# A change to a kernel

A Trainium2 kernel in raw Bass. Each change is traced through the code before it is run; then its result is given, and at the end why.

## The inputs

The reference program's inputs, by name, type and shape:

~~~text
x: float32 [12500, 128]
src: int32 [200000]
dst: int32 [200000]
edge_weight1: float32 [200000, 1]
L0_gnn_W1: float32 [256, 256]
L0_gnn_b1: float32 [256]
L0_gnn_W2: float32 [512, 128]
L0_gnn_b2: float32 [128]
L1_gnn_W_in: float32 [128, 128]
L1_gnn_b_in: float32 [128]
L1_gnn_Wq: float32 [2, 128, 128]
L1_gnn_bq: float32 [2, 128]
L1_gnn_Wk: float32 [2, 128, 128]
L1_gnn_bk: float32 [2, 128]
L1_gnn_Wv: float32 [2, 128, 128]
L1_gnn_bv: float32 [2, 128]
L1_gnn_We: float32 [2, 1, 128]
L1_gnn_Wskip: float32 [2, 128, 128]
L1_gnn_bskip: float32 [2, 128]
L1_gnn_Wbeta: float32 [2, 384, 1]
L1_gnn_bn_gamma: float32 [2, 128]
L1_gnn_bn_beta: float32 [2, 128]
~~~

## The kernel

This version passes the check below. Parts that the changes do not touch are left out, as marked.

~~~python
from contextlib import ExitStack, contextmanager
import concourse.bass as bass
from concourse import mybir
ALU = mybir.AluOpType
ACT = mybir.ActivationFunctionType
# ... lines 6 to 11 stand in the diff
D = 128
HID = 256
HEADS = 4
C = D // HEADS
# ... lines 16 to 18 left out
NB = -(-N // P)
NP = NB * P
CH = 32
GR = 4
KG = CH // GR
STEPS = -(-(-(-E // P) + NB - 1) // (P)) * P
STEPS = STEPS if STEPS % (2 * CH) == 0 else STEPS + CH
NC_ = STEPS // CH
PAIRS = NC_ // 2
# ... lines 28 to 33 stand in the diff
QW = D + HEADS
AW = HEADS * (C + 2)
MW = D + 1
RING = 2 * CH
# ... lines 38 to 41 left out
GROUPS = TILES // GR
RG = RING // GR
SB = RG * GR
LAPS, REST = divmod(GROUPS, 2 * RG)
EARLY = 8
SUM_BANKS = 4
# ... lines 48 to 50 left out
class Chain:
    def __init__(self, eng, sem):
        self.eng, self.sem, self.base, self.n = eng, sem, 0, 0
    def link(self, ins):
        self.n += 1
        ins.then_inc(self.sem, 1)
        self.eng.wait_ge(self.sem, self.base + self.n)
    def mark(self, ins):
        self.n += 1
        ins.then_inc(self.sem, 1)
        return self.n
    def need(self, mark):
        self.eng.wait_ge(self.sem, self.base + mark)
# ... lines 64 to 72 left out
def room(nc, phase):
    with ExitStack() as ctx:
        def sb(name, shape, dt=F32):
            return ctx.enter_context(nc.sbuf_tensor(f"{phase}_{name}", shape, dt))
        def psum(name, shape):
            return ctx.enter_context(nc.psum_tensor(f"{phase}_{name}", shape, F32))
        sems = []
        def sem(name):
            sems.append(nc.alloc_semaphore(f"{phase}_{name}"))
            return sems[-1]
        yield sb, psum, sem
# ... lines 84 to 87 left out
def bc(ap, dim, shape):
    return ap.unsqueeze(dim).to_broadcast(shape)
def declare(nc, t, ctx):
    def dram(name, shape, dt=F32):
# ... lines 92 to 97 stand in the diff
    t.slot_d = dram("ring_place_of_step", [STEPS], I32)
    t.bank_d = dram("bank_of_step", [STEPS], I32)
    t.end_d = dram("last_step_group_of_block", [NB], I32)
    t.need_d = dram("tile_group_of_step", [STEPS], I32)
    t.last_d = dram("step_group_of_last_use", [STEPS], I32)
    t.step_d = dram("step_records", [STEPS, HK])
# ... lines 104 to 112 left out
    t.kv_d = dram("key_value", [NP, 2 * D])
# ... lines 114 to 122 left out
def declare_sums(nc, t, ctx):
    t.acc = ctx.enter_context(nc.sbuf_tensor("sums", [P, NB * AW], F32))
def setup_phase(nc, t, x, edge_rows, last_dst):
    with room(nc, "setup") as (sb, psum, sem):
# ... lines 127 to 146 left out
        endi = sb("endi", [P, 1], I32)
        endg = sb("endg", [P, 1], I32)
        tval = sb("tval", [SJ, P])
        tcap = sb("tcap", [SJ, P])
        tci = sb("tci", [SJ, P], I32)
        bi = sb("bi", [SJ, P], I32)
# ... lines 153 to 158 stand in the diff
        df = sb("df", [P, SJ, P])
        sf = sb("sf", [P, SJ, P])
        rel = sb("rel", [P, SJ, P])
# ... lines 162 to 169 left out
        both = sb("both", [P, SJ])
# ... lines 171 to 174 left out
        psR = psum("ps_rows", [P, 512])
# ... lines 176 to 179 left out
        rows_in = [sem(f"rows_in{n}") for n in range(len(HALVES))]
        dst_ready, pen_step, rel_ready, pen_ready, srec_ready, turned, copied, tables_out, chain_v = (
# ... lines 182 to 184 left out
        with nc.Block() as block:
            @block.sync
            def _(sp):
                with nc.allow_non_contiguous_dma("small tables"):
                    sp.dma_start(lastd[:, :], last_dst.partition_broadcast(P)).then_inc(last_in, 16)
                    sp.dma_start(lastr[:, :], last_dst.rearrange(by_row, p=P)).then_inc(last_in, 16)
                    norm.sync(sp)
                    sp.wait_ge(rows_ready, 1)
# ... lines 193 to 198 stand in the diff
                    places = t.place_d.rearrange("(j a) (b e) -> (a b) j e", a=P // CH, e=P)
                    for n, (lo, hi) in enumerate(HALVES):
                        sp.wait_ge(rel_ready, n + 1)
                        sp.dma_start(places[:, lo:hi, :], rel[:, lo:hi, :]).then_inc(tables_out, 16)
                        sp.wait_ge(pen_ready, n + 1)
                        sp.dma_start(t.pen_d.rearrange("(j p) w -> p j w", p=P)[:, lo:hi, :], pen[:, lo:hi, :]).then_inc(tables_out, 16)
                        sp.wait_ge(copied, hi)
                        sp.dma_start(t.edge_d[:, :, P * lo:P * hi], erec[:, :, P * lo:P * hi]).then_inc(tables_out, 16)
                        sp.dma_start(t.src_d[:, P * lo:P * hi], srec_i[:, P * lo:P * hi]).then_inc(tables_out, 16)
# ... lines 208 to 214 stand in the diff
                pool.iota(part[:, :], [[0, 1]], 0, 1, allow_small_or_imprecise_dtypes=True).then_inc(iotas, 1)
                pool.iota(hv[:, :], [[1, HEADS * CH]], 0, -CH, allow_small_or_imprecise_dtypes=True).then_inc(iotas, 1)
                pool.iota(sval[:, :], [[P, SJ]], 0, 1, allow_small_or_imprecise_dtypes=True).then_inc(iotas, 1)
                pool.iota(svalm[:, :], [[P, SJ]], -1, 1, allow_small_or_imprecise_dtypes=True).then_inc(iotas, 1)
                pool.iota(first[:, :], [[P, SJ]], 1 - NB, 0, allow_small_or_imprecise_dtypes=True).then_inc(iotas, 1)
# ... lines 220 to 224 left out
                for n, (lo, hi) in enumerate(HALVES):
                    for j in range(lo, hi):
                        pool.indirect_dma_start(rec[:, j, :], None, edge_rows,
                                                bass.IndirectOffsetOnAxis(ap=ti[:, j:j + 1], axis=0)).then_inc(rows_in[n], 16)
                for n, (lo, hi) in enumerate(HALVES):
                    part_of = [P, hi - lo, P]
                    pool.wait_ge(dst_ready, n + 1)
                    pool.tensor_tensor(pen[:, lo:hi, 1:P], df[:, lo:hi, 1:P], df[:, lo:hi, 0:P - 1], ALU.subtract).then_inc(pen_step, 1)
                    pool.tensor_tensor(pen[:, lo:hi, P + 1:2 * P + 1], df[:, lo:hi, :],
                                       df[:, lo:hi, 0:1].to_broadcast(part_of), ALU.subtract).then_inc(pen_step, 1)
                    pool.tensor_tensor(pen[:, lo:hi, 2 * P + 1:3 * P + 1], df[:, lo:hi, :],
                                       df[:, lo:hi, P - 1:P].to_broadcast(part_of), ALU.subtract).then_inc(pen_step, 1)
            @block.vector
            def _(dve):
# ... lines 239 to 252 left out
                def count(out, j, lo, hi, against, op):
# ... lines 254 to 261 left out
                dve.sem_inc(cols_ready, 1)
# ... lines 263 to 269 left out
                link(dve.tensor_copy(lastuse[:, :], finf[:, :]))
                link(dve.tensor_scalar(lastuse[:, :], lastuse[:, :], GR.bit_length() - 1, None, ALU.arith_shift_right))
                dve.wait_ge(rows_turned, 1)
# ... lines 273 to 278 stand in the diff
                dve.sem_inc(rows_ready, 1)
                link(dve.tensor_scalar(below[:, :], bfull[:, :], part[:, 0:1], 0.0, ALU.is_le, ALU.add, accum_out=upto[:, :]))
                link(dve.tensor_tensor(ended[:, :], upto[:, :], part[:, :], ALU.add))
# ... lines 282 to 284 left out
                def records(n):
# ... lines 286 to 290 left out
                    dve.sem_inc(dst_ready, 1)
# ... lines 292 to 297 left out
                    dve.sem_inc(rel_ready, 1)
# ... lines 299 to 331 left out
            def _(pe):
                pe.wait_ge(cols_ready, 1)
                pe.transpose(psR[0:SJ, 0:P], tf[:, :], t.ident[:, :])
                pe.transpose(psR[0:SJ, P:2 * P], bf[:, :], t.ident[:, :]).then_inc(rows_turned, 1)
# ... lines 336 to 344 left out
            def _(act):
# ... lines 346 to 351 left out
                act.sem_inc(norm.h_ready, 2)
# ... lines 353 to 376 left out
    last = NG // 2 - 1
# ... lines 378 to 384 left out
class Norm:
# ... lines 386 to 392 left out
    def moments(self, dve, chain, x, h):
# ... lines 394 to 396 left out
        dve.sem_inc(self.go_aggr, 1)
# ... lines 398 to 401 left out
    def coefficients(self, dve, chain, n, h):
# ... lines 403 to 405 left out
        dve.sem_inc(self.ln_ready, 1)
# ... lines 407 to 459 left out
class OwnHidden:
    def __init__(self, t, w1, b1, sb, psum, sem):
# ... lines 462 to 494 left out
    def load(self, act, turn):
        n, h, g = turn
        act.dma_start(self.hb[:, h, :, :], block_rows(self.t.h_d)[:, bass.ds(n * 2, 2), :]).then_inc(self.h_in[h], 16)
# ... lines 498 to 524 left out
class OwnOutput:
    def __init__(self, t, w2, b2, sb, psum, sem):
# ... lines 527 to 540 left out
    def tensor(self, pe, turn):
# ... lines 542 to 545 left out
        if not (isinstance(n, int) and n >= SPANS):
# ... lines 547 to 549 left out
            for j in range(2):
                at = self.ps[:, D * j:D * j + D]
# ... lines 552 to 555 left out
    def load(self, act, turn):
        n, h, g = turn
        act.dma_start(self.gb[:, h, :, :], self.t.g_d.rearrange("c p n -> p c n")[:, :, bass.ds(n * SPAN, SPAN)]).then_inc(self.g_in[h], 16)
    def scalar(self, act, turn):
# ... lines 560 to 563 left out
        if not (isinstance(n, int) and n >= SPANS):
# ... lines 565 to 571 left out
            act.dma_start(block_rows(self.t.r_d)[:, bass.ds(n * 2, 2), :], self.out[:, h, :, :]).then_inc(self.stored[h], 16)
# ... lines 573 to 575 left out
def sage_edges(nc, t, table, src_cols, tag, own, weight, bias):
    with room(nc, tag) as (sb, psum, sem):
        own = own(t, weight, bias, sb, psum, sem)
        msg = sb("msg", [P, RING * MW])
        sel = sb("sel", [P, RING, P])
        src = sb("src", [P, 2, SB], I32)
        rel = sb("rel", [P, STEPS])
        slot = sb("slot", [1, STEPS], I32)
        bank = sb("bank", [1, STEPS], I32)
        need = sb("need", [1, STEPS // EARLY], I32)
# ... lines 586 to 589 left out
        ones_set, rel_in, slot_in, need_in, ends_in, last_in, go_p = (
            sem(k) for k in ("ones_set", "rel_in", "slot_in", "need_in", "ends_in", "last_in", "go_p"))
        src_in = [sem(f"src_in{b}") for b in range(2)]
        gathered = [sem(f"gathered{k}") for k in range(RG)]
        place_free, tiles_in, away_ready, sel_built, sel_ready, sums_ready, bank_free, chain_v = (
            sem(k) for k in ("place_free", "tiles_in", "away_ready", "sel_built", "sel_ready", "sums_ready", "bank_free", "chain_v"))
        with nc.Block() as block:
            @block.sync
            def _(sp):
                def load_src(b, n):
                    sp.dma_start(src[:, b, :], src_cols[:, bass.ds(n * SB, SB)]).then_inc(src_in[b], 16)
# ... lines 601 to 603 left out
                def half_lap(half, first):
                    for k in range(RG):
                        landed(k, half)
                        if k >= BEHIND or not first:
                            last = sp.value_load(lastuse[0:1, bass.ds(half * RG + (k - BEHIND), 1)],
                                                 min_val=0, max_val=STEPS // GR - 1)
# ... lines 610 to 658 left out
            def _(act):
                def release(c, k):
                    top = act.value_load(newest[0:1, bass.ds(c * KG + k, 1)], min_val=0, max_val=NB - 1)
                    if k % (EARLY // GR) == 0:
                        tiles = act.value_load(need[0:1, bass.ds(c * (CH // EARLY) + k * GR // EARLY, 1)],
                                               min_val=0, max_val=GROUPS - 1)
# ... lines 665 to 678 left out
                def chunk(n, h, used):
                    for k in range(KG):
                        release(n, k)
                        build(n + 1, 1 - h, k, used)
# ... lines 683 to 721 left out
            def _(pe):
# ... lines 723 to 729 left out
                def chunk_sums(g, h):
                    c2 = g * 4 + 2 * h
                    for k in range(KG):
                        q = k // (KG // 2)
                        if k % (KG // 2) == 0:
                            at = loaded(places, slot, (c2 + q) * (CH // 2), RING - 1)
                            to = loaded(banks, bank, (c2 + q) * (CH // 2), SUM_BANKS - 1)
# ... lines 737 to 754 left out
def sage_dense(nc, t, w1, w2):
    with room(nc, "sage_dense") as (sb, psum, sem):
# ... lines 757 to 761 left out
        both = sb("both", [P, 2, GN])
# ... lines 763 to 773 left out
        with nc.Block() as block:
            @block.sync
            def _(sp):
                def load(n):
                    if n >= 2:
                        sp.wait_ge(both_ready, 2 * n - 2)
                    sp.dma_start(own[:, n % 2, :, :], nodes(t.u_d, n)).then_inc(own_in[n % 2], 16)
# ... lines 781 to 888 left out
    for lo, name in ((0, "q"), (QW, "k"), (QW + D, "v")):
# ... lines 890 to 899 left out
def output_project(nc, t, a):
    with room(nc, "output") as (sb, psum, sem):
# ... lines 902 to 918 left out
        half = sb("half", [P, 2, GB])
# ... lines 920 to 923 left out
        kv = sb("kv", [P, 2, GB, 2 * D])
# ... lines 925 to 941 left out
        with nc.Block() as block:
            @block.sync
            def _(sp):
                def load(n):
                    if n >= 3:
                        sp.wait_ge(z_ready, n - 2)
                        sp.wait_ge(exp_done, n - 2)
                    sp.dma_start(y[:, n % 3, :, :], block_rows(t.r_d)[:, n * GB:(n + 1) * GB, :]).then_inc(r_in[n % 3], 16)
# ... lines 950 to 956 left out
                for i in range(NG + 2):
# ... lines 958 to 966 left out
                    if 0 <= i - 2 < NG:
                        n = i - 2
                        sp.wait_ge(qkv_ready, 4 * n + 4)
                        sp.dma_start(block_rows(t.kv_d)[:, n * GB:(n + 1) * GB, :], kv[:, n % 2, :, :]).then_inc(kv_out[n % 2], 16)
# ... lines 971 to 976 left out
            def _(pool):
                chain = Chain(pool, chain_p)
                link = chain.link
                def mean(n):
                    pool.tensor_tensor(z_of(n), z_of(n), bc(per_block(t.inv, n), 2, [P, GB, D]), ALU.mult).then_inc(mean_ready, 1)
# ... lines 982 to 1004 left out
            def _(dve):
# ... lines 1006 to 1028 left out
                def take(n, part):
                    lo, hi = QUADS[part]
                    ps = psP[:, 2 * (part % 2):2 * (part % 2) + hi - lo, :]
                    rows = t.qreg[:, n * GB * QW:(n + 1) * GB * QW].rearrange("p (j w) -> p j w", w=QW)[:, lo:hi, :]
# ... lines 1033 to 1096 left out
            def _(act):
                def exponentials(n, lo, hi):
# ... lines 1099 to 1101 left out
                    for j in range(lo, hi):
                        at = n * GB + j
# ... lines 1104 to 1107 left out
                def apply(n):
# ... lines 1109 to 1111 left out
                    for j in range(GB):
                        at = n * GB + j
# ... lines 1114 to 1138 left out
                    if 0 <= i - 1 < NG:
                        enter(i - 1)
                act.wait_ge(exp_done, NG)
# ... lines 1142 to 1155 stand in the diff
        kv = sb("kv", [P, RING, 2 * D])
        sel = sb("sel", [P, SELG, GR, P])
        selT = sb("selT", [P, SELG, GR * P])
        place = sb("place", [P, 2, 2 * GR * P])
# ... lines 1160 to 1166 stand in the diff
        qwe = sb("qwe", [P, HEADS, CH])
        fwd = sb("fwd", [HR, P])
        run = sb("run", [HR, P])
        top = sb("top", [HR, P])
        below = sb("below", [HR, P])
        expo = sb("expo", [HR, P])
# ... lines 1173 to 1176 left out
        picked = sb("picked", [HR, 2, CH])
        side = sb("side", [HR, 2])
        newtop = sb("newtop", [HEADS, 1])
        drop = sb("drop", [HEADS, 1])
        fac = sb("fac", [HEADS, 1])
        facm = sb("facm", [HEADS, HEADS])
# ... lines 1183 to 1201 stand in the diff
            sem(k) for k in ("rows_ready", "ends_ready", "ends_summed", "sides_ready", "sides_spread", "drop_ready",
# ... lines 1203 to 1211 stand in the diff
            return kv[:, h * CH + k * GR:h * CH + k * GR + GR, :]
        with nc.Block() as block:
# ... lines 1214 to 1220 stand in the diff
                                 .partition_broadcast(P)).then_inc(place_in[q % 2], 16)
                for g in range(PAIRS):
                    for h in range(2):
                        c = g * 2 + h
                        sp.wait_ge(scored, c + 1)
                        sp.dma_start(src[:, h, :], t.src_d[:, bass.ds(c * CH, CH)]).then_inc(src_in[h], 16)
                        sp.wait_ge(wd_used, c + 1)
# ... lines 1228 to 1235 stand in the diff
                        places(c, h, g, 2)
                        sp.wait_ge(rel_used, c + 1)
                        sp.dma_start(rel[:, h, :], t.edge_d[:, 0, bass.ds(c * CH, CH)]).then_inc(rel_in[h], 16)
# ... lines 1239 to 1263 stand in the diff
                def multiply(a, k):
                    c, h, g = a
                    keys = slots(h, k)[:, :, 0:D].rearrange("p (b s) d -> p b s d", s=2)
                    dve.wait_ge(q_ready, KG * c + k + 1 + SELG)
                    dve.wait_ge(gathered[h * KG + k], 16 * GR * g + 16 * GR)
                    return mark(dve.tensor_tensor(keys, query(k)[:, :, :, 0:D], keys, ALU.mult))
# ... lines 1270 to 1274 left out
                def edge_term(a, k):
                    c, h, g = a
                    if k == 0:
                        dve.wait_ge(wd_in[h], 96 * g + 96)
                    w = wd[:, h, 0, k * GR:k * GR + GR].rearrange("p (b s) -> p b s", s=2)
                    dve.tensor_tensor(qwe[:, :, k * GR:k * GR + GR].rearrange("p h (b s) -> p b s h", s=2),
                                      query(k)[:, :, :, D:QW], bc(w, 3, [P, 2, 2, HEADS]), ALU.mult).then_inc(q_used, 1)
                def scores(a, k):
                    m = multiply(a, k)
                    edge_term(a, k)
                    need(m)
                    score_sum(a, k)
                def weigh(b, k):
                    c, h, g = b
# ... lines 1289 to 1305 stand in the diff
                    return mark(dve.tensor_tensor(values, values, bc(rescale[:, :], 2, [P, HEADS, C]), ALU.mult))
                def softmax(b, fill):
# ... lines 1308 to 1314 stand in the diff
                    dve.tensor_tensor(near, near, bc(wd[:, h, 1, :], 1, [P, HEADS, CH]), ALU.add).then_inc(scored, 1)
                    fill(0)
                    dve.wait_ge(rows_ready, c + 1)
                    m = mark(dve.tensor_tensor_scan(fwd[:, :], pen[:, h, 0:P], rows, -BIG, ALU.add, ALU.max))
                    need(m)
                    m = mark(dve.tensor_tensor_scan(run[:, ::-1], pen[:, h, P:0:-1], fwd[:, ::-1], -BIG, ALU.add, ALU.max))
# ... lines 1321 to 1333 left out
                    dve.tensor_tensor(sides[:, 1, :], fromright[:, 1:CH + 1], step[2], ALU.add).then_inc(sides_ready, 1)
                    need(m1)
                    m = mark(dve.tensor_tensor(newtop[:, :], fromright[:, 0:1], sides[:, 0, 0:1], ALU.max))
                    need(m)
                    m = mark(dve.tensor_tensor(drop[:, :], fromleft[:, 0:1], newtop[:, :], ALU.subtract))
# ... lines 1339 to 1345 stand in the diff
                    need(m)
                    m = mark(dve.tensor_reduce(side[:, :], picked[:, :, :], AX_X, ALU.add))
                    need(m)
                    m = mark(dve.scalar_tensor_tensor(top[:, :], pen[:, h, P + 1:2 * P + 1], side[:, 0:1], run[:, :],
# ... lines 1350 to 1354 left out
                    dve.tensor_tensor(below[:, :], rows, top[:, :], ALU.subtract).then_inc(below_ready, 1)
# ... lines 1356 to 1363 left out
                    dve.tensor_copy(mine[:, :, DEN:DEN + HEADS], p)
                    dve.tensor_tensor(mine[:, :, DEN + HEADS:D], p, bc(wd[:, h, 0, :], 2, [P, CH, HEADS]), ALU.mult)
                    m = mark(dve.tensor_scalar(rescale[:, :], psFac, 1.0, None, ALU.add))
                    need(m)
                    dve.sem_inc(wd_used, 1)
# ... lines 1369 to 1409 stand in the diff
                for g in range(PAIRS - 1):
                    stages(chunk(g + 1, 0), chunk(g, 1))
                    stages(chunk(g + 1, 1), chunk(g + 1, 0))
                stages(None, chunk(PAIRS - 1, 1))
# ... lines 1414 to 1430 stand in the diff
                    pe.wait_ge(q_used, KG * c + k + 1)
                    for i in range(GR):
                        last = pe.matmul(psQ[:, 2 * (k % 2) + i // 2, (i % 2) * QW:(i % 2) * QW + QW],
# ... lines 1434 to 1451 stand in the diff
                    pe.wait_ge(scored, c + 1 + 2)
                    pe.sem_inc(go_t, 1)
                    pe.transpose(rows, score[:, h, :, :].rearrange("p h t -> p (h t)"), t.ident[:, :]).then_inc(rows_ready, 1)
                    if a is not None:
                        queries(a, 1, at)
                    pe.wait_ge(ends_ready, c + 1)
                    pe.sem_inc(go_t, 1)
                    pe.matmul(psEnds[:, 0:CH], ends[:, 0, :], t.tsel[:, :], start=True, stop=True)
                    pe.matmul(psEnds[:, CH:2 * CH], ends[:, 1, :], t.tsel[:, :], start=True, stop=True).then_inc(ends_summed, 1)
                    pe.wait_ge(sides_ready, c + 1)
                    pe.sem_inc(go_t, 1)
                    pe.matmul(psSides, t.hselT[:, :], sides[:, :, :].rearrange("p s t -> p (s t)"),
# ... lines 1464 to 1481 stand in the diff
                for k in range(KG):
                    if k == KG // 2:
                        at = blocks_of(chunk(0, 0), 1)
                    queries(chunk(0, 0), k, at)
                queries(chunk(0, 1), 0, blocks_of(chunk(0, 1), 0))
# ... lines 1487 to 1494 left out
            def _(act):
                act.sem_inc(place_used, 2)
                act.sem_inc(rel_used, 2)
                def select(b, k):
# ... lines 1499 to 1505 stand in the diff
                                       scale=-1.0).then_inc(away_ready, 1)
# ... lines 1507 to 1513 stand in the diff
                    q = k // 2
                    if k % 2 == 0:
                        act.wait_ge(place_in[q % 2], 32 * c + (16 * (q // 2) + 16))
                    act.wait_ge(q_ready, KG * c + k + 1)
                    act.activation(selT[:, k % SELG, :], place[:, q % 2, (k % 2) * GR * P:(k % 2 + 1) * GR * P], ACT.Abs,
                                   bias=t.minus[:, 0:1]).then_inc(awayT_ready, 1)
                    act.wait_ge(awayT_ready, KG * c + k + 1)
                    if k % 2 == 1:
                        act.sem_inc(place_used, 1)
                    act.activation(selT[:, k % SELG, :], selT[:, k % SELG, :], ACT.Relu, bias=1.0,
                                   scale=-1.0).then_inc(selT_ready, 1)
                def stages(a, b, following):
# ... lines 1526 to 1531 left out
                    if a is not None:
                        select_turned(a, 5)
                    select(b, 3)
                    act.wait_ge(drop_ready, c + 1)
                    act.activation(fac[:, :], drop[:, :], ACT.Exp).then_inc(fac_exp, 1)
# ... lines 1537 to 1546 stand in the diff
                    select_turned(chunk(0, 0), k)
                for k in range(SELG):
                    select_turned(chunk(0, 1), k)
                stages(chunk(0, 1), chunk(0, 0), chunk(1, 0))
                with act.Fori(0, PAIRS - 2) as g:
# ... lines 1552 to 1556 left out
def conv_after(nc, t, layer, a, out):
    final = layer == LAYERS - 1
    with room(nc, f"after{layer}") as (sb, psum, sem):
# ... lines 1560 to 1573 left out
        kv = work[:, :, :].rearrange("p (b k) n -> p b (k n)", b=2).rearrange("p b (j d) -> p b j d", j=GB)
        wide = sb("wide", [P, GB, HEADS, C])
# ... lines 1576 to 1611 left out
        with nc.Block() as block:
            @block.sync
            def _(sp):
                def load(n):
                    sp.dma_start(hT[:, columns(n)], t.hT_d[:, columns(n)]).then_inc(h_in[n], 16)
# ... lines 1617 to 1636 left out
                else:
                    for i in range(NG + 1):
# ... lines 1639 to 1641 left out
                        if i >= 1:
                            n = i - 1
                            sp.wait_ge(qkv_ready, 4 * n + 4)
                            sp.dma_start(rows_of(t.kv_d, n), kv[:, n % 2, :, :]).then_inc(stored[n % 2], 16)
# ... lines 1646 to 1649 left out
            def _(dve):
                chain = Chain(dve, chain_v)
                link = chain.link
                def front(n):
# ... lines 1654 to 1660 left out
                    dve.tensor_tensor(made[:, n % 2, :, :, :], g[:, :, 2 * HEADS:AW].rearrange("p j (h c) -> p j h c", h=HEADS),
                                      bc(r, 3, full4), ALU.mult).then_inc(front_ready, 1)
                def gated(n):
                    dve.wait_ge(gate_ready, n + 1)
                    dve.tensor_tensor(xrT[:, n % 3, :], xrT[:, n % 3, :], outT[:, n % 3, :], ALU.subtract).then_inc(dif_done, 1)
# ... lines 1666 to 1678 left out
                dve.tensor_copy(wall[:, :, :], bc(wcols[:, :], 2, [P, 2, P])).then_inc(w_ready, 1)
# ... lines 1680 to 1696 left out
                dve.tensor_tensor(shift[:, :], beta[:, :], shift[:, :], ALU.subtract).then_inc(shift_ready, 1)
# ... lines 1698 to 1700 left out
                def take(n, part):
                    lo, hi = QUADS[part]
                    banks = psP[:, 2 * (part % 2):2 * (part % 2) + hi - lo, :]
                    rows = t.qreg[:, n * GB * QW:(n + 1) * GB * QW].rearrange("p (j w) -> p j w", w=QW)[:, lo:hi, :]
# ... lines 1705 to 1730 left out
            def _(pool):
                chain = Chain(pool, chain_p)
                def weigh(n):
                    pool.wait_ge(front_ready, 2 * n + 2)
                    if n >= 1:
                        pool.wait_ge(out_ready, n)
                    chain.link(pool.tensor_tensor(wide[:, :, :, :], bc(edge[:, n % 2, :, :], 3, full4),
                                                  bc(web[:, :].rearrange("p (h c) -> p h c", h=HEADS), 1, full4), ALU.mult))
                    pool.tensor_tensor(made[:, n % 2, :, :, :], made[:, n % 2, :, :, :], wide[:, :, :, :],
                                       ALU.add).then_inc(out_ready, 1)
# ... lines 1741 to 1757 left out
            def _(pe):
# ... lines 1759 to 1792 left out
                def turn_back(n):
# ... lines 1794 to 1796 left out
                    for j in range(GB):
                        at = 1024 * (n % 2) + P * j
# ... lines 1799 to 1854 left out
def lay_out(inputs):
# ... lines 1856 to 1859 left out
    src = np.zeros((STEPS * P,), a["src"].dtype)
# ... lines 1861 to 1865 left out
    rows = dst.reshape(STEPS, P)
# ... lines 1867 to 1904 left out
~~~

## The check

Each version is built for the chip and then run in the instruction-level simulator with its race detector on. The run must end, and the outputs must be finite and agree with the reference within bounds. A version can fail by a data race, a semaphore race, a deadlock, NaN or inf, wrong values, a read of memory that it has not written, or a refusal by the build. The simulator fills memory that was never written with NaN and refuses most reads of bytes that still belong to an earlier tile.

## Change 1, to the kernel above

~~~diff
--- before.py
+++ after.py
@@ -6,6 +6,7 @@
 AX_X = mybir.AxisListType.X
 F32 = mybir.dt.float32
 I32 = mybir.dt.int32
+BF16 = mybir.dt.bfloat16
 P = 128
 N = 12500
 E = 200000
@@ -28,6 +29,8 @@
 SJ = STEPS // P
 HALVES = ((0, SJ // 2), (SJ // 2, SJ))
 RW = 3 * P + 2
+WB = GR // 2
+WLEN = 2 * CH + KG
 GB = 7
 NG = NB // GB
 GN = GB * P
@@ -92,6 +95,7 @@
         return nc.dram_tensor(name, shape, dt, kind="Internal").ap()
     def sb(name, shape, dt=F32):
         return ctx.enter_context(nc.sbuf_tensor(name, shape, dt))
+    t.w_d = dram("window_records", [NC_, WLEN], I32)
     t.b_d = dram("block_of_step", [NC_, CH], I32)
     t.edge_d = dram("edge_records", [P, RK, STEPS])
     t.src_d = dram("source_records", [P, STEPS], I32)
@@ -153,6 +157,11 @@
         slot = sb("slot", [SJ, P], I32)
         need = sb("need", [SJ, P], I32)
         bank = sb("bank", [SJ, P], I32)
+        basef = sb("basef", [SJ, P // GR])
+        basei = sb("basei", [SJ, P // GR], I32)
+        local = sb("local", [SJ, P])
+        upper = sb("upper", [SJ, P])
+        where = sb("where", [SJ, P], I32)
         finf = sb("finf", [SJ, P])
         lastuse = sb("lastuse", [SJ, P], I32)
         rec = sb("rec", [P, SJ, RW], I32)
@@ -193,6 +202,10 @@
                     for table, rows_i in ((t.slot_d, slot), (t.need_d, need), (t.last_d, lastuse), (t.bank_d, bank),
                                           (t.b_d.rearrange("c b -> (c b)"), bi)):
                         sp.dma_start(table.rearrange(by_row, p=P), rows_i[:, :]).then_inc(tables_out, 16)
+                    chunks = t.w_d.rearrange("(j q) w -> j q w", q=P // CH)
+                    for lo, rows_i in ((0, where), (CH, basei), (CH + KG, bi)):
+                        wide = rows_i[:, :].rearrange("j (q t) -> j q t", q=P // CH)
+                        sp.dma_start(chunks[:, :, lo:lo + wide.shape[2]], wide).then_inc(tables_out, 16)
                     sp.wait_ge(ends_ready, 1)
                     sp.dma_start(t.end_d.rearrange("(p a) -> p a", a=1), endg[0:NB, :],
                                  allow_slow_non_contiguous=True).then_inc(tables_out, 16)
@@ -208,7 +221,7 @@
                     sp.wait_ge(srec_ready, 1)
                     sp.dma_start(t.step_d.rearrange("(j p) w -> p j w", p=P), srec[:, :, :],
                                  allow_slow_non_contiguous=True).then_inc(tables_out, 16)
-                    sp.wait_ge(tables_out, 16 * (7 + 4 * len(HALVES)))
+                    sp.wait_ge(tables_out, 16 * (10 + 4 * len(HALVES)))
             @block.gpsimd
             def _(pool):
                 pool.iota(t.iota[:, :], [[1, P]], 0, 0, allow_small_or_imprecise_dtypes=True).then_inc(iotas, 1)
@@ -273,6 +286,13 @@
                 link(dve.tensor_scalar(tcap[:, :], psR[0:SJ, 0:P], TILES - 1.0, None, ALU.min))
                 link(dve.tensor_copy(tci[:, :], tcap[:, :]))
                 link(dve.tensor_copy(bi[:, :], psR[0:SJ, P:2 * P]))
+                of_window = psR[0:SJ, P:2 * P].rearrange("j (g e) -> j g e", e=GR)
+                link(dve.tensor_scalar(basef[:, :], of_window[:, :, 0], float(NB - GR), None, ALU.min))
+                link(dve.tensor_copy(basei[:, :], basef[:, :]))
+                link(dve.tensor_tensor(local[:, :].rearrange("j (g e) -> j g e", e=GR), of_window,
+                                       bc(basef[:, :], 2, [SJ, P // GR, GR]), ALU.subtract))
+                link(dve.tensor_scalar(upper[:, :], local[:, :], float(WB), 512.0 - WB * AW, ALU.is_ge, ALU.mult))
+                link(dve.scalar_tensor_tensor(where[:, :], local[:, :], float(AW), upper[:, :], ALU.mult, ALU.add))
                 link(dve.tensor_scalar(need[:, :], tci[:, :], GR.bit_length() - 1, None, ALU.arith_shift_right))
                 link(dve.tensor_scalar(bank[:, :], bi[:, :], SUM_BANKS - 1, None, ALU.bitwise_and))
                 link(dve.tensor_scalar(slot[:, :], tci[:, :], RING - 1, None, ALU.bitwise_and))
@@ -1142,14 +1162,20 @@
                 act.activation(lse[:, :], tot[:, :], ACT.Ln).then_inc(lse_ready, 1)
 def chunk(g, half):
     return g * 2 + half, half, g
-PAIR = 2
-KP = CH // PAIR
-BANKS = 3
 SELG = 4
 NEAR = 3
 DEN = D - 2 * HEADS
-ADDS = (0, 7, 14, 20, 26, CH)
-PAIRS_OF = ((0, 4), (4, 7), (7, 10), (10, 13), (13, KP))
+LASTK = -(-(-(-E // P) + NB - 1 - (NC_ - 1) * CH) // GR)
+BLKS = 3
+assert NEAR < LASTK <= KG
+def groups(a):
+    c = a[0]
+    return LASTK if isinstance(c, int) and c == NC_ - 1 else KG
+def slots_of(a, b):
+    ks = range(NEAR, groups(a)) if a is not None else [None]
+    count, n = groups(b), len(ks)
+    at = [-(-count * i // n) for i in range(n + 1)]
+    return list(zip(ks, at, at[1:]))
 def conv_edges(nc, t, tag):
     with room(nc, tag) as (sb, psum, sem):
         HR = HEADS * CH
@@ -1160,7 +1186,8 @@
         src = sb("src", [P, 2, CH], I32)
         rel = sb("rel", [P, 2, CH])
         wd = sb("wd", [P, 2, 2, CH])
-        blk = sb("blk", [1, 2, CH], I32)
+        blk = sb("blk", [1, BLKS, WLEN], I32)
+        zero = sb("zero", [P, WB * AW], BF16)
         pen = sb("pen", [HR, 2, PW])
         stp = sb("stp", [HEADS, 2, CH, HK])
         score = sb("score", [P, 2, HEADS, CH])
@@ -1183,19 +1210,20 @@
         node = sb("node", [HEADS, P])
         rescale = sb("rescale", [P, HEADS])
         psQ = psum("ps_query", [P, 4, 512])
-        psC = psum("ps_sums", [P, BANKS, 512])
-        psM = psum("ps_small", [P, 512])
-        rows = psM[0:HR, 0:P]
-        psEnds = psM[0:HEADS, P:P + 2 * CH]
-        psSides = psM[0:HR, 192:192 + 2 * CH]
-        psFac = psM[:, 256:256 + HEADS]
-        psExp = psM[:, 264:264 + HR]
-        rel_in, wd_in, blk_in, src_in, place_in = (
-            [sem(f"{k}{h}") for h in range(2)] for k in ("rel_in", "wd_in", "blk_in", "src_in", "place_in"))
+        psC = psum("ps_sums", [P, 4 * 512])
+        small = WB * AW
+        rows = psC[0:HR, small:small + P]
+        psExp = psC[:, 512 + small:512 + small + HR]
+        psEnds = psC[0:HEADS, 1024 + small:1024 + small + 2 * CH]
+        psSides = psC[0:HR, 1024 + small + 2 * CH:1024 + small + 4 * CH]
+        psFac = psC[:, 1536 + small:1536 + small + HEADS]
+        rel_in, wd_in, src_in, place_in = (
+            [sem(f"{k}{h}") for h in range(2)] for k in ("rel_in", "wd_in", "src_in", "place_in"))
+        blk_in = [sem(f"blk_in{b}") for b in range(BLKS)]
         gathered = [sem(f"gathered{k}") for k in range(2 * KG)]
         go_v, go_p, go_t, chain_v = (sem(k) for k in ("go_v", "go_p", "go_t", "chain_v"))
-        scored, wd_used, rel_used, blk_used, away_ready = (
-            sem(k) for k in ("scored", "wd_used", "rel_used", "blk_used", "away_ready"))
+        scored, wd_used, rel_used, bases_read, places_read, zero_set, away_ready = (
+            sem(k) for k in ("scored", "wd_used", "rel_used", "bases_read", "places_read", "zero_set", "away_ready"))
         sel_ready, selT_ready, awayT_ready, place_used, q_ready, q_used = (
             sem(k) for k in ("sel_ready", "selT_ready", "awayT_ready", "place_used", "q_ready", "q_used"))
         rows_ready, ends_ready, ends_summed, sides_ready, sides_spread, drop_ready, fac_exp, fac_ready = (
@@ -1203,9 +1231,8 @@
                              "fac_exp", "fac_ready"))
         below_ready, expo_ready, expo_turned, pv_ready, sums_ready, ps_used = (
             sem(k) for k in ("below_ready", "expo_ready", "expo_turned", "pv_ready", "sums_ready", "ps_used"))
-        def sums_of(h, step):
-            w = (step % PAIR) * AW
-            return psC[:, (KP * h + step // PAIR) % BANKS, w:w + AW]
+        def window(n):
+            return psC[:, 1024 * (n % 2):1024 * (n % 2) + 1024].rearrange("p (b w) -> p b w", b=2)[:, :, 0:WB * AW]
         def query(k):
             return psQ[:, 2 * (k % 2):2 * (k % 2) + 2, 0:2 * QW].rearrange("p b (s w) -> p b s w", s=2)
         def slots(h, k):
@@ -1214,7 +1241,6 @@
             @block.sync
             def _(sp):
                 flat = t.place_d.rearrange("c n -> (c n)")
-                steps = t.b_d.rearrange("c n -> (c n)")
                 def places(c, h, g, q):
                     sp.wait_ge(place_used, 4 * c + q + 1)
                     sp.dma_start(place[:, q % 2, :], flat[bass.ds(c * (CH * P) + q * (2 * GR * P), 2 * GR * P)]
@@ -1228,8 +1254,10 @@
                         sp.dma_start(wd[:, h, :, :], t.edge_d[:, 1:3, bass.ds(c * CH, CH)]).then_inc(wd_in[h], 16)
                         places(c, h, g, 0)
                         places(c, h, g, 1)
-                        sp.wait_ge(blk_used, c + 1)
-                        sp.dma_start(blk[:, h, :], steps[bass.ds(c * CH, CH)].rearrange("(a n) -> a n", a=1)).then_inc(blk_in[h], 16)
+                        if c >= BLKS:
+                            sp.wait_ge(bases_read, c - BLKS + 1)
+                            sp.wait_ge(places_read, c - BLKS + 1)
+                        sp.dma_start(blk[:, c % BLKS, :], t.w_d[c:c + 1, :]).then_inc(blk_in[c % BLKS], 16)
                         for k in range(HEADS):
                             sp.dma_start(pen[CH * k:CH * k + CH, h, :], t.pen_d[bass.ds(c * CH, CH), :]).then_inc(wd_in[h], 16)
                         sp.dma_start(stp[:, h, :, :], t.step_d[bass.ds(c * CH, CH), :].partition_broadcast(HEADS)).then_inc(wd_in[h], 16)
@@ -1239,25 +1267,30 @@
                         places(c, h, g, 3)
             @block.gpsimd
             def _(pool):
-                with pool.Fori(0, PAIRS) as g:
+                def gathers(a):
+                    c, h, g = a
+                    pool.wait_ge(src_in[h], 16 * g + 16)
+                    for k in range(groups(a)):
+                        pool.wait_ge(sums_ready, KG * c + k + 1)
+                        pool.sem_inc(go_p, 1)
+                        for i in range(GR):
+                            j = k * GR + i
+                            pool.indirect_dma_start(
+                                kv[:, h * CH + j, :], None, t.kv_d,
+                                bass.IndirectOffsetOnAxis(ap=src[:, h, j:j + 1], axis=0)).then_inc(gathered[h * KG + k], 16)
+                with pool.Fori(0, PAIRS - 1) as g:
                     for h in range(2):
-                        c = g * 2 + h
-                        pool.wait_ge(src_in[h], 16 * g + 16)
-                        for k in range(KG):
-                            pool.wait_ge(sums_ready, KP * c + 2 * k + 2)
-                            pool.sem_inc(go_p, 1)
-                            for i in range(GR):
-                                j = k * GR + i
-                                pool.indirect_dma_start(
-                                    kv[:, h * CH + j, :], None, t.kv_d,
-                                    bass.IndirectOffsetOnAxis(ap=src[:, h, j:j + 1], axis=0)).then_inc(gathered[h * KG + k], 16)
+                        gathers(chunk(g, h))
+                for h in range(2):
+                    gathers(chunk(PAIRS - 1, h))
             @block.vector
             def _(dve):
                 chain = Chain(dve, chain_v)
                 link, mark, need = chain.link, chain.mark, chain.need
-                regs = [dve.alloc_register(f"{tag}_sumblock{i}") for i in range(CH // 2)]
-                for s, n in ((scored, 2), (wd_used, 2), (blk_used, 2), (q_used, 2), (ps_used, 2)):
+                regs = [dve.alloc_register(f"{tag}_sumblock{i}") for i in range(KG + 1)]
+                for s, n in ((scored, 2), (wd_used, 2), (q_used, 2)):
                     dve.sem_inc(s, n)
+                dve.memset(zero[:, :], 0.0).then_inc(zero_set, 1)
                 link(dve.memset(fromleft[:, :], -BIG))
                 link(dve.memset(fromright[:, :], -BIG))
                 link(dve.memset(t.acc[:, :], 0.0))
@@ -1289,17 +1322,18 @@
                     values = slots(h, k)[:, :, D:2 * D].rearrange("p i (h c) -> p i h c", h=HEADS)
                     dve.tensor_tensor(values, values, bc(slots(h, k)[:, :, DEN:DEN + HEADS], 3, [P, GR, HEADS, C]),
                                       ALU.mult).then_inc(pv_ready, 1)
-                def blocks_of(b, half):
+                def bases_of(b):
                     c, h, g = b
-                    if half == 0:
-                        dve.wait_ge(blk_in[h], 16 * g + 16)
-                        dve.sem_inc(go_v, 1)
-                    dve.load(regs, blk[0:1, h, half * (CH // 2):(half + 1) * (CH // 2)])
-                    if half == 1:
-                        dve.sem_inc(blk_used, 1)
-                    return [dve.snap(r, min_val=0, max_val=NB - 1) for r in regs]
+                    dve.wait_ge(blk_in[c % BLKS], 16 * (c // BLKS) + 16)
+                    dve.sem_inc(go_v, 1)
+                    dve.load(regs, blk[0:1, c % BLKS, CH:CH + KG + 1])
+                    dve.sem_inc(bases_read, 1)
+                    return [dve.snap(r, min_val=0, max_val=NB - 1 if i == KG else NB - GR) for i, r in enumerate(regs)]
                 def rescaled(b, at):
-                    a = t.acc[:, bass.ds(at[0] * AW, AW)]
+                    c, h, g = b
+                    if c > 0:
+                        dve.wait_ge(ps_used, KG * c)
+                    a = t.acc[:, bass.ds(at[KG] * AW, AW)]
                     tops = a[:, 0:2 * HEADS].rearrange("p (k h) -> p k h", h=HEADS)
                     values = a[:, 2 * HEADS:AW].rearrange("p (h c) -> p h c", h=HEADS)
                     dve.tensor_tensor(tops, tops, bc(rescale[:, :], 1, [P, 2, HEADS]), ALU.mult)
@@ -1308,7 +1342,7 @@
                     c, h, g = b
                     step = [stp[:, h, :, n] for n in range(HK)]
                     near = score[:, h, :, :]
-                    dve.wait_ge(q_used, KG * c + KG + 2)
+                    dve.wait_ge(q_used, KG * c + groups(b) + 2)
                     need(chain.n)
                     m = mark(dve.tensor_tensor(near, near, qwe[:, :, :], ALU.add))
                     need(m)
@@ -1339,7 +1373,7 @@
                     need(m)
                     dve.tensor_scalar(drop[:, :], drop[:, :], 0.0, None, ALU.min).then_inc(drop_ready, 1)
                     dve.tensor_copy(fromleft[:, 0:1], fromleft[:, CH:CH + 1])
-                    at = blocks_of(b, 0)
+                    at = bases_of(b)
                     dve.wait_ge(sides_spread, c + 1)
                     m = mark(dve.tensor_tensor(picked[:, :, :], psSides.rearrange("p (s t) -> p s t", s=2),
                                                bc(t.tsel[:, :], 1, [HR, 2, CH]), ALU.mult))
@@ -1369,41 +1403,34 @@
                     return at
                 def stages(a, b):
                     c, h, g = b
-                    before = [None]
-                    def add(step, at):
-                        j = step // PAIR
-                        if step % PAIR == 0:
-                            dve.wait_ge(sums_ready, KP * c + (j + 1 + 2 * KP))
-                        if step > 0 and step % PAIR == 0:
-                            dve.wait_ge(ps_used, KP * c + (j + 2))
-                        else:
-                            need(before[0])
-                        acc = t.acc[:, bass.ds(at[step % (CH // 2)] * AW, AW)]
-                        ins = dve.tensor_tensor(acc, acc, sums_of(h, step), ALU.add)
-                        if step % PAIR < PAIR - 1:
-                            before[0] = mark(ins)
-                        else:
-                            ins.then_inc(ps_used, 1)
+                    def add(k):
+                        n = KG * c + k
+                        dve.wait_ge(sums_ready, n + 1 + 2 * KG)
+                        if n > 0:
+                            dve.wait_ge(ps_used, n)
+                        acc = t.acc[:, bass.ds(at[k] * AW, GR * AW)].rearrange("p (b w) -> p b w", b=2)
+                        dve.tensor_tensor(acc, acc, window(n), ALU.add).then_inc(ps_used, 1)
                     def fill(k):
                         if a is not None:
                             scores(a, k)
                     at = softmax(b, fill)
                     weigh(b, 0)
-                    before[0] = rescaled(b, at)
-                    for k in range(1, KG):
+                    scaled = rescaled(b, at)
+                    lead = groups(b) if a is not None else 3
+                    for k in range(1, lead):
                         weigh(b, k)
-                    for k in range(NEAR, KG):
+                    need(scaled)
+                    for k, lo, hi in slots_of(a, b):
                         if a is not None:
                             m = multiply(a, k)
                             edge_term(a, k)
-                        lo, hi = ADDS[k - NEAR], ADDS[k - NEAR + 1]
-                        for step in range(lo, hi):
-                            if step == CH // 2:
-                                at = blocks_of(b, 1)
-                            add(step, at)
-                            if step == lo and a is not None:
+                        for n in range(lo, hi):
+                            add(n)
+                            if n == lo and a is not None:
                                 need(m)
                                 score_sum(a, k)
+                            if lead + n < groups(b):
+                                weigh(b, lead + n)
                 for k in range(KG):
                     scores(chunk(0, 0), k)
                 stages(chunk(0, 1), chunk(0, 0))
@@ -1414,17 +1441,26 @@
             @block.tensor
             def _(pe):
                 pe.sem_inc(q_ready, SELG)
-                pe.sem_inc(sums_ready, 2 * KP)
+                pe.sem_inc(sums_ready, 2 * KG)
+                pe.wait_ge(zero_set, 1)
                 regs = [pe.alloc_register(f"{tag}_queryblock{i}") for i in range(CH // 2)]
+                wregs = [pe.alloc_register(f"{tag}_windowplace{i}") for i in range(CH // 2)]
                 def loaded():
                     return [pe.snap(r, min_val=0, max_val=NB - 1) for r in regs]
                 def blocks_of(a, half):
                     c, h, g = a
                     if half == 0:
-                        pe.wait_ge(blk_in[h], 16 * g + 16)
+                        pe.wait_ge(blk_in[c % BLKS], 16 * (c // BLKS) + 16)
                         pe.sem_inc(go_t, 1)
-                    pe.load(regs, blk[0:1, h, half * (CH // 2):(half + 1) * (CH // 2)])
+                    lo = CH + KG + half * (CH // 2)
+                    pe.load(regs, blk[0:1, c % BLKS, lo:lo + CH // 2])
                     return loaded()
+                def window_places(b, half):
+                    c, h, g = b
+                    pe.load(wregs, blk[0:1, c % BLKS, half * (CH // 2):(half + 1) * (CH // 2)])
+                    if half == 1:
+                        pe.sem_inc(places_read, 1)
+                    return [pe.snap(r, min_val=0, max_val=512 + (WB - 1) * AW) for r in wregs]
                 def queries(a, k, at):
                     c, h, g = a
                     pe.wait_ge(selT_ready, KG * c + k + 1)
@@ -1434,18 +1470,24 @@
                                          selT[:, k % SELG, P * i:P * i + P],
                                          t.qreg[:, bass.ds(at[(k * GR + i) % (CH // 2)] * QW, QW)], start=True, stop=True)
                     last.then_inc(q_ready, 1)
-                def sums(b, lo, hi):
+                def sums(b, lo, hi, to):
                     c, h, g = b
-                    for j in range(lo, hi):
-                        k = j // (GR // PAIR)
-                        if j % (GR // PAIR) == 0:
-                            pe.wait_ge(pv_ready, KG * c + k + 1)
-                            pe.wait_ge(sel_ready, KG * c + k + 1)
-                        pe.wait_ge(ps_used, KP * c + j + (1 if h == 0 and j < 2 else 0))
-                        for step in range(PAIR * j, PAIR * j + PAIR):
-                            last = pe.matmul(sums_of(h, step), sel[:, k % SELG, step % GR, :],
-                                             kv[:, h * CH + step, DEN:2 * D], start=True, stop=True)
+                    for k in range(lo, hi):
+                        n = KG * c + k
+                        if k == KG // 2:
+                            to = window_places(b, 1)
+                        if n >= 2:
+                            pe.wait_ge(ps_used, n - 1)
+                        for half in range(2):
+                            pe.matmul(window(n)[:, half, :], zero[:, 0:P], zero[:, :], start=True, stop=True)
+                        pe.wait_ge(pv_ready, n + 1)
+                        pe.wait_ge(sel_ready, n + 1)
+                        for i in range(GR):
+                            j = k * GR + i
+                            last = pe.matmul(psC[:, bass.ds(to[j % (CH // 2)] + 1024 * (n % 2), AW)], sel[:, k % SELG, i, :],
+                                             kv[:, h * CH + j, DEN:2 * D], start=False, stop=False, skip_group_check=True)
                         last.then_inc(sums_ready, 1)
+                    return to
                 def stages(a, b, following):
                     c, h, g = b
                     at = loaded()
@@ -1464,18 +1506,19 @@
                               start=True, stop=True).then_inc(sides_spread, 1)
                     if a is not None:
                         queries(a, 2, at)
+                    to = window_places(b, 0)
                     pe.wait_ge(expo_ready, c + 1)
                     pe.sem_inc(go_t, 1)
                     pe.transpose(psExp, expo[:, :], t.ident[0:HR, 0:HR])
                     pe.wait_ge(fac_ready, c + 1)
                     pe.sem_inc(go_t, 1)
                     pe.matmul(psFac, node[:, :], facm[:, :], start=True, stop=True).then_inc(expo_turned, 1)
-                    for k in range(NEAR, KG):
+                    for k, lo, hi in slots_of(a, b):
                         if a is not None:
                             if k == KG // 2:
                                 at = blocks_of(a, 1)
                             queries(a, k, at)
-                        sums(b, *PAIRS_OF[k - NEAR])
+                        to = sums(b, lo, hi, to)
                     if following is not None:
                         queries(following, 0, blocks_of(following, 0))
                 at = blocks_of(chunk(0, 0), 0)
@@ -1499,7 +1542,7 @@
                     c, h, g = b
                     if k == 0:
                         act.wait_ge(rel_in[h], 16 * g + 16)
-                    act.wait_ge(sums_ready, KP * c + 2 * k + 2 + 2 * KP - 2 * SELG)
+                    act.wait_ge(sums_ready, KG * c + k + 1 + 2 * KG - SELG)
                     for i in range(GR):
                         j = k * GR + i
                         act.activation(sel[:, k % SELG, i, :], t.iota[:, :], ACT.Abs, bias=rel[:, h, j:j + 1],
@@ -1507,7 +1550,7 @@
                     act.wait_ge(away_ready, CH * c + GR * k + GR)
                     act.activation(sel[:, k % SELG, :, :], sel[:, k % SELG, :, :], ACT.Relu, bias=1.0,
                                    scale=-1.0).then_inc(sel_ready, 1)
-                    if k == KG - 1:
+                    if k == groups(b) - 1:
                         act.sem_inc(rel_used, 1)
                 def select_turned(a, k):
                     c, h, g = a
@@ -1537,10 +1580,11 @@
                     act.wait_ge(below_ready, c + 1)
                     act.activation(expo[:, :], below[:, :], ACT.Exp).then_inc(expo_ready, 1)
                     if a is not None:
-                        select_turned(a, 6)
-                        select_turned(a, 7)
+                        for k in range(6, groups(a)):
+                            select_turned(a, k)
                     for k in range(SELG):
-                        select(b, SELG + k)
+                        if SELG + k < groups(b):
+                            select(b, SELG + k)
                         if following is not None:
                             select_turned(following, k)
                 for k in range(KG):
~~~

### Trace

**1. The hunks, in order.**
- `BF16`, `WB` = 2, `WLEN` = 72 are added.
- DRAM table `w_d` [NC_, 72] is added.
- Setup gains SBUF `basef`, `basei`, `local`, `upper`, `where`.
- Three more DMAs go on `tables_out`; the final count goes from 7 to 10.
- Five DVE instructions compute the window base and place from `psR`.
- `LASTK`, `BLKS` = 3, `groups` and `slots_of` replace the pair constants.
- `blk` becomes [1, 3, 72]; `zero` is bf16 [128, 272].
- `psC` becomes 4 banks; `rows`, `psExp`, `psEnds`, `psSides`, `psFac` move into them from column 272.
- `bases_read`, `places_read`, `zero_set` replace `blk_used`; `window(n)` is new.
- SP loads `blk[:, c % 3]`.
- Pool peels the last pair; `sums_ready` counts per group.
- DVE: 9 registers, `bases_of`, a wait in `rescaled`, new `add`.
- PE: `wregs`, `window_places`, zeroing matmuls, register-addressed `start=False` matmuls.
- ACT: new `sums_ready` count, loops bounded by `groups`.

**2. Numbers.** NB = 98; ⌈E/P⌉ = 1563; 1563 + 97 = 1660; STEPS = 1664; NC_ = 52; PAIRS = 26; SJ = 13; KG = 8; AW = 136; `small` = 272. LASTK = ⌈(1660 − 1632)/4⌉ = 7, so the assert holds. PSUM takes 4 + 4 = 8 banks. Regions end at 400, 912, 1360, 1424 and 1812, each inside its bank.

**3. Setup tables.** `chunks` has q = 4. `where` fills columns 0:32, `basei` 32:40, `bi` 40:72. The readers match: `window_places` reads 0:32, `blocks_of` 40:72, `bases_of` 32:41, whose ninth value is the first step's block. The new links precede `dve.sem_inc(rows_ready, 1)`, which SP waits on. Each has at most one PSUM input. `where` for local 0..3 is 0, 136, 272 + 240 = 512, 408 + 240 = 648, equal to `max_val`. That local stays in 0..3 depends on `bf`, whose lines are left out. `acc` at base 94 ends at 98·136, the tensor's end.

**4. Can `c % BLKS` be formed?** The SP loop is `for g in range(PAIRS)`, so `c` is an integer. The DVE loop is also a Python `range`. The PE's main loop is left out; `if n >= 2` there needs an integer `c`.

**5. `blk` reuse.** Load c overwrites chunk c − 3's slot after `bases_read` and `places_read` reach c − 2. `places_read` follows the last PE load of that chunk, `window_places(b, 1)`; `blocks_of` for it ran a stage earlier. `window_places(b, 0)` has no wait of its own, but the `blocks_of` call with half 0 for that same chunk waited on the same `blk_in` earlier on PE. In chunk 51, k = 4 lies below 7, so the second half loads. Load c is needed by `blocks_of(following, 0)` at the end of stage b = c − 2, and its waits are met in stage c − 3.

**6. Counts in ordinary stages.** `slots_of` with count 8, n = 5 gives 0, 2, 4, 5, 7, 8. `sums_ready` starts at 16; `add(n)` waits n + 17, the completion of sum n. PE zeroes window n after `ps_used` ≥ n − 1, that is after add n − 2, the last reader of those columns. Pool waits 8c + k + 1, the sum of chunk c − 2, group k. ACT waits n + 13, sum n − 4, the last reader of that `sel` slot. `rescaled` waits for all adds of the previous chunk.

**7. Last stages.** For a = 51, b = 50: ks = 3..6, bounds 0, 2, 4, 6, 8. Group 7 of chunk 51 gets no gather, query, `select_turned` or score. `q_used` reaches 2 + 408 + 7, equal to the wait in `softmax`. `score`, `qwe` and `kv` of group 7 hold older chunks' finite values, written in this phase. With a = None, lead = 3: weigh 0, 1, 2, then weigh 3..6 after add 0..3, each before PE needs it. No count is left unreachable in the printed lines.

**8. Accumulation flags.** Each zeroing matmul has `start=True`, which clears the bank's bits and sets them on columns 0:272; the later matmuls add. The Trainium skill, PSUM — Partial Sum Buffer, states that such a matmul clears the whole bank's bits, so the small `start=True` writes matter. They are issued before the slot loop, and that page says matmuls start and complete in program order, so none falls inside a window's group. `psExp` data survives zeroing, since only bits are cleared.

**9. Bank map.** Even windows use banks 0 and 1 with `rows` and `psExp`; odd windows use banks 2 and 3 with `psEnds`, `psSides`, `psFac`. The same page states that two engines on one bank and quadrant collide even at disjoint columns. Before the change these regions had `psM` to themselves.

**10. Next stage's small writes against the last adds.** Does the `rows` transpose (bank 0) overlap add 8c − 2 or 8c − 1? It waits `scored` ≥ c + 3, incremented by a DVE instruction issued after those adds, with `need(chain.n)` and `need(m)` between. PE has therefore seen DVE pass them. `psEnds`, `psSides`, `psExp`, `psFac` wait on still later DVE or ACT signals. DVE reads `rows` between `rows_ready` and `below_ready`, while PE writes only bank 2, `psEnds` and `psSides`; those alternate with their DVE readers by `ends_summed`, `sides_ready`, `sides_spread`.

**11. Zeroing against the reads of `psExp` and `psFac`.** PE order at the end of the small part: transpose into `psExp`, matmul into `psFac` with `expo_turned`, then `queries(a, 3)`, then `sums`. In `sums` the zeroing matmuls come before `pe.wait_ge(pv_ready, n + 1)`. For k = 0 the only wait ahead of them is `ps_used` ≥ 8c − 1, met by the previous stage's adds. Window 8c is even, so its second zeroing matmul writes bank 1, columns 0:272, all partitions.

DVE consumes the turned exponentials after `expo_turned`: `tensor_copy(mine[...], p)` and the product with `wd`. The definition of `p` is left out; `psExp` is written only to be read by a PSUM-capable engine after that same signal, whichever line does it.

**12. Does `queries(a, 3)` order them?** It waits `q_used` ≥ 8(c+1) + 4. With the initial 2, this is met by `edge_term(a, 1)`, issued as `fill(1)` inside `softmax`. `multiply(a, 3)` comes only after all weighs, and the fills are k = 0, 1, 2. The position of `fill(1)` is left out; it fills a latency gap, and only a place after the last read of `psExp` would close this. `selT_ready` for k = 3 comes from ACT in the previous stage. With a = None there is no `queries` call at all, so in the last stage PE goes from `expo_turned` straight to zeroing bank 1, with `ps_used` ≥ 407 long met. The PE write and the read of `psExp` are released at the same moment in one bank.

**13. Bank 3.** Window 8c + 1 is zeroed after PE waited `pv_ready` ≥ 8c + 1, from `weigh(b, 0)`, which follows the `psFac` read and `need(m)`. That pair is ordered.

**14. Forecast.** Counts, shapes and values close in the printed lines. The bank 1 pair of steps 11 and 12 has different bytes but the same bank, two engines, and no semaphore between them, certainly in the last stage and probably from chunk 0. The expected first failure is a PSUM bank conflict. A pass needs detection by byte only; a refusal of the 9 plus 32 registers or of the register-addressed matmul output ranks below.

Verdict before the run: it fails with a data race (chance of passing: 42 in 100).

### Result

The version failed with a data race.

~~~text
PsumBankConflict: PSUM bank conflict (core 0): DVE READ(conv0_ps_sums) and the earlier PE WRITE(conv0_ps_sums) both use PSUM bank 5, partitions 0-31, and nothing orders them: the earlier instruction is PE instruction #4502 and engine DVE is only synchronized with PE instructions through #4496.
Prior Instruction I-36827 :  PE Matmult out=[dt.float32@conv0_ps_sums_set+512:[[2048, 128], [1, 272]]] in=[dt.bfloat16@conv0_zero_set:[[272, 128], [1, 272]], dt.bfloat16@conv0_zero_set:[[272, 128], [1, 128]]] start_tensor_calc=True stop_tensor_calc=True tile_size=(128, 128) tile_position=(0, 0) 
Current Instruction I-25299 : DVE TensorCopy wait:S[conv0_expo_turned]>=1 out=[dt.float32@conv0_kv_set+120:[[16384, 128], [256, 32], [1, 4]]] in=[dt.float32@conv0_ps_sums_set+784:[[2048, 128], [1, 32], [32, 4]]] 
~~~

## Trying a fix

Steps 11 and 12 found this: the PE's #4502 is the second zeroing matmul of window 0 (`conv0_ps_sums_set+512`, 272 columns), and the DVE's `TensorCopy` reads `psExp` at +784 after `expo_turned` >= 1. The zeroing must wait on `pv_ready`, which `weigh(b, 0)` raises after that read.

~~~diff
--- before.py
+++ after.py
@@ -1479,7 +1479,7 @@
                         if n >= 2:
                             pe.wait_ge(ps_used, n - 1)
+                        pe.wait_ge(pv_ready, n + 1)
                         for half in range(2):
                             pe.matmul(window(n)[:, half, :], zero[:, 0:P], zero[:, :], start=True, stop=True)
-                        pe.wait_ge(pv_ready, n + 1)
                         pe.wait_ge(sel_ready, n + 1)
                         for i in range(GR):
~~~

`weigh(b, 0)` stands after both reads of `psExp` and the read of `psFac`, so every zeroing of a chunk now follows them, the last stage included. No count changes, and zeroing raises no semaphore, so the earlier wait adds no cycle. What may still show is a second fault hidden so far: another small region against a window, a register-addressed output, or accumulation left with `stop=False`. Chance of passing: 77 in 100.

The patched version passed the check.

The run confirms that ordering the zeroing behind `pv_ready` removes the conflict and that no second fault shows in this check; the patched version was not run on a chip. It cures the fault and keeps the whole change. It gives up the zeroing of a window while the DVE still weighs that group. A narrower place would be a `pv_ready` wait before the zeroing for k = 0 alone, which no run tested.

## Why change 1 failed

The rule that decides the case agrees with the Trainium skill, PSUM — Partial Sum Buffer: two engines on one bank and quadrant collide even at disjoint columns. In the kernel before the change the small region lay in `psM`, a bank no sum matmul wrote, so its reads needed no order against the sums. A chip is harmed when the two overlap: that page gives a collision error and wrong read data.

The trace in hindsight. Steps 11 and 12 decided it, by the real cause. Step 10's "PE writes only bank 2" overlooks `queries(a, 1, at)` and `queries(a, 2, at)`, which write `psQ`; harmless. Step 11's "`ps_used` ≥ 8c − 1" does not apply in the failing chunk 0, where `if n >= 2` skips the wait. Step 11 rested on the left-out `p`, step 12 on the left-out `fill(1)`, step 3 on `bf`, step 4 on the PE loop. The message settles the first two: the copy reads `psExp`, and nothing orders it against the zeroing in chunk 0. It also shows that detection is by bank. The patched version keeps the registers and the register-addressed output and passes, so the doubts of a refusal fall, and with them those over `bf` and the PE loop as far as this check reaches.

To carry over. When small PSUM regions are packed into banks that matmul windows also use, list every PE write to each bank, zeroing matmuls included, and check that semaphores order it against the other engine's reads and writes of that bank in the same 32-partition quadrants, whatever the columns.
